# A change to a kernel

A Trainium2 kernel in raw Bass. Each change is traced through the code before it is run; then its result is given, and at the end why.

## The inputs

From the reference program:

~~~python
kernel_name = 'mk_decoder_preln_d1_seqx_r4_7a3bfb'
~~~

The reference program's inputs, by name, type and shape:

~~~text
x: float32 [32, 100, 256]
ctx_1024: float32 [32, 361, 256]
mask_SxS2_ik0: int32 [100, 361]
L0_attn_ln_w: float32 [256]
L0_attn_ln_b: float32 [256]
L0_attn_in_proj_w: float32 [1288, 256]
L0_attn_conv_w: float32 [768, 4]
L0_attn_conv_b: float32 [768]
L0_attn_A_log: float32 [8]
L0_attn_D: float32 [8]
L0_attn_dt_bias: float32 [8]
L0_attn_gamma: float32 [512]
L0_attn_out_proj_w: float32 [256, 512]
L0_xattn_Wq: float32 [16, 256, 16]
L0_xattn_Wk: float32 [16, 256, 16]
L0_xattn_Wv: float32 [16, 256, 16]
L0_xattn_Wo: float32 [256, 256]
L0_ffn_Wg: float32 [256, 8]
L0_ffn_W1: float32 [8, 256, 512]
L0_ffn_W2: float32 [8, 512, 256]
~~~

## The kernel

This version passes the check below. Parts that the changes do not touch are left out, as marked.

~~~python
from contextlib import ExitStack
import numpy as np
import concourse.bass as bass
from concourse import mybir
F32 = mybir.dt.float32
F32R = mybir.dt.float32r
I32 = mybir.dt.int32
ACT = mybir.ActivationFunctionType
ALU = mybir.AluOpType
AX = mybir.AxisListType
P = 128
SEQS, L, D = 32, 100, 256
# ... lines 13 to 35 left out
def mamba_block(nc, x_res, t, later, routing):
    with ExitStack() as ctx:
# ... lines 38 to 53 left out
        after = sb("after", [L, L])
# ... lines 55 to 169 left out
        def _(sp):
# ... lines 171 to 191 left out
            later.load(sp)
            routing.load(sp)
# ... lines 194 to 549 left out
PAIRS, PL = NH // 2, 2 * DK
TERMS = 3
QW = 256
MASKED = -1e30
class CrossConstants:
# ... lines 555 to 586 left out
    def load(self, sp):
        t = self.t
        loads = [
            (self.w_raw[:, 0], t["wk"].rearrange("(k p) n -> p k n", p=P)),
            (self.w_raw[:, 1], t["wv"].rearrange("(k p) n -> p k n", p=P)),
            (self.mask_raw[0:NH, :], t["mask"][0:NH, :]), (self.mask_raw[NH:NH + L, :], t["mask"]),
            (self.mask_row[:], t["mask"]), (self.pick_raw[:], t["pick"]), (self.place[:], t["place"]),
            (self.shift_raw[:], t["shift"]), (self.ident[:], t["ident"]),
            (self.wq[:], t["wq"].rearrange("(k p) n -> p k n", p=P)),
            (self.wo[:], t["wo"].rearrange("(k p) n -> p k n", p=P)),
        ]
        assert len(loads) == self.LOADS
        for dst, src in loads:
            sp.dma_start(dst, src).then_inc(self.loaded, 16)
        for n in range(2):
            self.load_context(sp, n, n)
# ... lines 603 to 634 left out
def cross_block(nc, x_res, x_out, constants, routing, split, key_turn, query_turn):
    with ExitStack() as ctx:
# ... lines 637 to 659 left out
        queries = pair("queries", [TERMS * PL, PAIRS, QW], F32R)
# ... lines 661 to 672 left out
        act_chi = sem("act_chi")
        p_clo = sem("p_clo")
# ... lines 675 to 678 left out
        pe_nt = sem("pe_nt")
        act_nt = sem("act_nt")
        pe_q = sem("pe_q")
        act_qhi = sem("act_qhi")
        v_q = sem("v_q")
        p_zero = sem("p_zero")
        k_out = sem("k_out")
        q_out = sem("q_out")
        kq_in = [sem(f"kq_in{i}") for i in range(2)]
        pe_k = sem("pe_k")
        act_khi = sem("act_khi")
        v_klo = sem("v_klo")
        pe_v = sem("pe_v")
        act_v = sem("act_v")
        pe_max = sem("pe_max")
        v_max = sem("v_max")
        pe_maxt = sem("pe_maxt")
        v_shift = sem("v_shift")
        pe_score = sem("pe_score")
        act_exp = sem("act_exp")
        pe_pv = sem("pe_pv")
        act_o = sem("act_o")
        pe_ot = sem("pe_ot")
        v_rden = sem("v_rden")
        v_on = sem("v_on")
        pe_ont = sem("pe_ont")
        act_ont = sem("act_ont")
        pe_wo = sem("pe_wo")
        v_x2 = sem("v_x2")
        STEPS = 2 * len(ROWS)
        NC = len(ROWS)
        TURNS = TERMS + 2 * TERMS
        KEY_TERM = (0, 1, 0)
        QUERY_TERM = (0, 0, 1)
        def after(m, p, k):
            return m + (p + k) // 2, (p + k) % 2
        def at(m, p):
            return 2 * m + p
        def pipeline(eng, prologue, sequence):
            prologue()
            for m in range(SEQS // 2):
                sequence(m, 0)
                sequence(m, 1)
        def q_psum():
            return psum[:, MISC, 0:KD * L].rearrange("p (k l) -> p k l", k=KD)
        max_t = psum[0:NH, O, NG * L:NG * L + L]
        def score_pairs(banks):
            return banks.rearrange("p (j q) -> p j q", q=QW)[:, :, 0:2 * L]
        def has(m, p, k):
            return type(m) is not int or 0 <= 2 * m + p + k < SEQS
        block = ctx.enter_context(nc.Block())
        @block.sync
        def _(sp):
            def load(m, p):
                constants.load_context(sp, at(m, p), p)
            def store_turn(m, p):
                n = at(m, p)
                if has(m, p, -2):
                    sp.wait_ge(kq_in[p], 16 * TURNS * m)
                sp.wait_ge(v_klo, KD * (n + 1))
                for term, src in enumerate((k_hi, k_lo)):
                    sp.dma_start(key_turn[p, term].rearrange("(k q) c -> q k c", q=P), src[:].bitcast(F32)
                                 ).then_inc(k_out, 16)
                sp.wait_ge(v_q, n + 1)
                for term, src in enumerate((q_hi, q_lo)):
                    sp.dma_start(query_turn[p, term].rearrange("(k q) l -> q k l", q=P), src[:].bitcast(F32)
                                 ).then_inc(q_out, 16)
            def load_turn(m, p):
                n = at(m, p)
                if has(m, p, -2):
                    sp.wait_ge(pe_score, STEPS * (n - 1))
                sp.wait_ge(k_out, 32 * (n + 1))
                for i in range(TERMS):
                    sp.dma_start(keys[p][PL * i:PL * (i + 1)].bitcast(F32),
                                 key_turn[p, KEY_TERM[i]].rearrange("(r i) c -> i r c", i=PL)).then_inc(kq_in[p], 16)
                sp.wait_ge(q_out, 32 * (n + 1))
                for i in range(TERMS):
                    for j in range(2):
                        rows = slice(PL * i + DK * j, PL * i + DK * (j + 1))
                        sp.dma_start(queries[p][rows, :, j * L:(j + 1) * L].bitcast(F32),
# ... lines 759 to 771 stand in the diff
                    m2, p2 = after(m, p, 2)
                    sp.wait_ge(act_chi, at(m2, p2) + 1)
                    sp.wait_ge(p_clo, at(m2, p2) + 1)
                    load(*after(m, p, 4))
                if has(m, p, 2):
                    store_turn(*after(m, p, 2))
                    load_turn(*after(m, p, 2))
                if has(m, p, -1):
                    mb, pb = after(m, p, -1)
                    sp.wait_ge(v_x2, at(mb, pb) + 1)
                    sp.dma_start(x_out[at(mb, pb)], x_res[:, at(mb, pb), :]).then_inc(x2_out, 16)
                s = at(m, p)
                if s % 2 and s < SEQS - 1:
                    weights.load(sp, s // 2 + 1)
                if s == SEQS - 1:
                    weights.keep(sp, weights.PIECES - 1)
            pipeline(sp, lambda: None, sequence)
            sp.wait_ge(v_x2, SEQS)
            sp.dma_start(x_out[SEQS - 1], x_res[:, SEQS - 1, :]).then_inc(x2_out, 16)
            sp.wait_ge(x2_out, 16 * SEQS)
            sp.wait_ge(weights.kept, 32 * weights.PIECES)
        @block.tensor
        def _(pe):
            pe.wait_ge(constants.ready, constants.steps)
            def split_product(out, a_hi, a_lo, b_hi, b_lo, start, stop):
                pe.matmul(out, a_hi, b_hi, start=start, stop=False)
                pe.matmul(out, a_lo, b_hi, start=False, stop=False)
                return pe.matmul(out, a_hi, b_lo, start=False, stop=stop)
            def norm_transposes(m, p):
                n = at(m, p)
                pe.wait_ge(v_norm, n + 1)
                if n >= 4:
                    pe.wait_ge(v_x2, n - 3)
                elif n >= 1:
                    pe.wait_ge(v_q, n)
                for k in range(KD):
                    last = pe.transpose(psum[:, MISC, k * L:(k + 1) * L], normed[p][:, k * P:(k + 1) * P],
                                        ident[0:L, 0:L])
                last.then_inc(pe_nt, 1)
            def project_q(m, p):
                pe.wait_ge(act_nt, at(m, p) + 1)
                for k in range(KD):
                    for d in range(KD):
                        last = pe.matmul(psum[:, MISC, k * L:(k + 1) * L], wq[:, d, k * P:(k + 1) * P],
                                         norm_t[:, d, :], start=d == 0, stop=d == KD - 1)
                last.then_inc(pe_q, 1)
            def project_k(m, p):
                n = at(m, p)
                pe.wait_ge(p_clo, n + 1)
                if n >= 2:
                    pe.wait_ge(v_max, NH * (n - 1))
                if n == 1:
                    pe.wait_ge(act_v, NC)
                for k in range(KD):
                    cols = slice(k * P, (k + 1) * P)
                    for d in range(KD):
                        last = split_product(psum[:, KV + k, 0:CP], w_hi[:, 0, d, cols], w_lo[:, 0, d, cols],
                                             ctx_hi[p][:, d, :], ctx_lo[p][:, d, :], d == 0, d == KD - 1)
                    last.then_inc(pe_k, 1)
            def project_v(m, p, c):
                n = at(m, p)
                if c < 2 and n == 0:
                    pe.wait_ge(v_klo, c + 1)
                elif c < 2 and has(m, p, 1):
                    pe.wait_ge(v_klo, KD * (n + 1) + c + 1)
                elif c < 2:
                    pe.wait_ge(v_max, NH * n)
                else:
                    pe.wait_ge(act_v, NC * n + 1)
                start, rows = ROWS[c]
                for d in range(KD):
                    last = split_product(psum[0:rows, KV + c % 2, 0:D], ctx_hi[p][:, d, start:start + rows],
                                         ctx_lo[p][:, d, start:start + rows], w_hi[:, 1, d, :], w_lo[:, 1, d, :],
                                         d == 0, d == KD - 1)
                last.then_inc(pe_v, 1)
            def max_scores(m, p, heads):
                n = at(m, p)
                for h in heads:
                    if h == 0:
                        pe.wait_ge(kq_in[p], 16 * TURNS * (m + 1))
# ... lines 852 to 858 left out
                    pe.matmul(psum[0:L, KV + (h + 1) % 2, 0:CP], queries[p][:, r, j * L:(j + 1) * L],
# ... lines 860 to 866 left out
            def scores(m, p, i, halves=(0, 1)):
# ... lines 868 to 872 left out
                for half in halves:
# ... lines 874 to 876 left out
                    for j in range(2):
                        pe.matmul(out[:, QW * j:QW * (j + 1)], keys[p][:, 2 * g + j, cols],
                                  queries[p][:, 2 * g + j, :], start=j == 0, stop=False)
# ... lines 880 to 992 left out
        def _(act):
            act.wait_ge(constants.ready, constants.steps)
            def split_context(m, p):
# ... lines 996 to 998 left out
                act.copy(ctx_hi[p][:], ctx_raw[p][:]).then_inc(act_chi, 1)
# ... lines 1000 to 1019 left out
                    "p (h d) -> p h d", h=NH)).then_inc(act_v, 1)
            def exps(m, p, i):
                n = at(m, p)
                pr, c = i // NC, i % NC
                rows = ROWS[c][1]
                act.wait_ge(pe_score, STEPS * n + i + 1)
                if c == 0 and has(m, p, -1):
                    act.wait_ge(pe_pv, 2 * n - 1 + pr)
                first = SCORE + 2 * (i % 2)
                act.activation(probs[pr][0:rows, c, :].rearrange("p (a b) -> p a b", b=2 * L),
                               score_pairs(psum[0:rows, first:first + 2, :].rearrange("p h q -> p (h q)")),
                               ACT.Exp).then_inc(act_exp, 1)
            def o_copy(m, p):
                n = at(m, p)
                act.wait_ge(pe_pv, 2 * (n + 1))
                if has(m, p, -1):
                    act.wait_ge(pe_ot, n)
                act.copy(o_t[:], psum[:, O, 0:NG * L].rearrange("p (g l) -> p g l", g=NG)).then_inc(act_o, 1)
            def on_copy(m, p):
                n = at(m, p)
                act.wait_ge(pe_ont, n + 1)
                act.copy(on_t[:], psum[:, MISC, 0:KD * L].rearrange("p (k l) -> p k l", k=KD)).then_inc(act_ont, 1)
            def prologue():
                split_context(0, 0)
                key_copy(0, 0)
                norm_copy(0, 0)
                queries_high(0, 0)
                split_context(0, 1)
                for c in range(NC):
                    value_copy(0, 0, c)
                key_copy(0, 1)
                norm_copy(0, 1)
                queries_high(0, 1)
                split_context(1, 0)
            def sequence(m, p):
                nxt = after(m, p, 1) if has(m, p, 1) else None
                prv = after(m, p, -1) if has(m, p, -1) else None
                aft = after(m, p, 2) if has(m, p, 2) else None
                if aft:
                    key_copy(*aft)
                    norm_copy(*aft)
                exps(m, p, 0)
                if aft:
                    queries_high(*aft)
                exps(m, p, 1)
                if nxt:
                    value_copy(*nxt, 0)
                    value_copy(*nxt, 1)
                routing.scalar_piece(act, at(m, p), psum[:, O, :])
                if nxt:
                    value_copy(*nxt, 2)
                exps(m, p, 2)
                if has(m, p, 3):
                    split_context(*after(m, p, 3))
                exps(m, p, 3)
                s = at(m, p)
                if s % 2 == 0:
                    weights.high(act, s // 2)
                if prv:
                    on_copy(*prv)
                exps(m, p, 4)
                exps(m, p, 5)
                if not nxt:
                    routing.shares(act, 6)
                o_copy(m, p)
            pipeline(act, prologue, sequence)
            on_copy(SEQS // 2 - 1, 1)
            for k in range(KD):
                routing.turned_copy(act, 7, k, psum[:, SCORE + k, :])
        @block.gpsimd
        def _(pool):
            pool.wait_ge(constants.ready, constants.steps)
            def split_context(m, p):
                n = at(m, p)
                pool.wait_ge(act_chi, n + 1)
                pool.tensor_tensor(ctx_lo[p][:], ctx_raw[p][:], ctx_hi[p][:].bitcast(F32), ALU.subtract
                                   ).then_inc(p_clo, 1)
            def power(m, p):
                pool.wait_ge(v_var, at(m, p) + 1)
                pool.tensor_tensor(rstd[:], var_eps[:], neg_half[:], ALU.pow).then_inc(p_rstd, 1)
# ... lines 1100 to 1109 stand in the diff
                if has(m, p, 3):
                    power(*after(m, p, 3))
                    split_context(*after(m, p, 3))
                s = at(m, p)
                if s % 2 == 0:
                    weights.low(pool, s // 2)
                if s < SEQS - 1:
                    routing.gpsimd_piece(pool, s)
                else:
                    routing.scatter(pool, 5, range(3, UNITS))
                    routing.scatter(pool, 6, range(0, 2))
                    routing.power(pool, 7)
                    routing.scatter(pool, 6, range(2, 4))
                    routing.power(pool, 8)
                    routing.scatter(pool, 6, range(4, UNITS))
            pipeline(pool, prologue, sequence)
        @block.vector
        def _(dve):
            dve.wait_ge(constants.ready, constants.steps)
            routing.set_up(dve)
            def statistics(m, p):
                n = at(m, p)
                dve.bn_stats(stats[:], x_res[:, n, :]).then_inc(v_ln, 1)
                wait_before(dve, idle[:, 0:1], [(v_ln, 2 * n + 1)])
                dve.bn_aggr(mean_var[:], stats[:]).then_inc(v_ln, 1)
                dve.wait_ge(v_ln, 2 * n + 2)
                dve.tensor_scalar(var_eps[:], mean_var[:, 1:2], EPS, None, ALU.add).then_inc(v_var, 1)
            def normalize(m, p):
                n = at(m, p)
                dve.wait_ge(p_rstd, n + 1)
                if has(m, p, -2):
                    dve.wait_ge(pe_nt, n - 1)
                dve.tensor_scalar(normed[p][:], x_res[:, n, :], mean_var[:, 0:1], rstd[:, 0:1], ALU.subtract,
                                  ALU.mult).then_inc(v_norm, 1)
            def key_low(m, p):
                n = at(m, p)
                for k in range(KD):
                    dve.wait_ge(act_khi, KD * n + k + 1)
                    if has(m, p, -1):
                        dve.wait_ge(k_out, 32 * n)
                    dve.tensor_tensor(k_lo[:, k, :], psum[:, KV + k, 0:CP], k_hi[:, k, :].bitcast(F32), ALU.subtract
                                      ).then_inc(v_klo, 1)
            def queries_low(m, p):
                n = at(m, p)
                dve.wait_ge(act_qhi, n + 1)
                if has(m, p, -1):
                    dve.wait_ge(q_out, 32 * n)
                dve.scalar_tensor_tensor(q_lo[:], q_psum(), 0.25, q_hi[:].bitcast(F32), ALU.mult, ALU.subtract
                                         ).then_inc(v_q, 1)
            def maxima(m, p, heads):
                n = at(m, p)
                for h in heads:
                    if h == 0 and has(m, p, -1):
                        dve.wait_ge(pe_maxt, n)
                    dve.wait_ge(pe_max, NH * n + h + 1)
                    dve.tensor_tensor_reduce(out=scored[h % 2][:], in0=psum[0:L, KV + (h + 1) % 2, 0:CP], in1=bias_row[:],
                                             scale=1.0, scalar=-3e38, op0=ALU.add, op1=ALU.max,
                                             accum_out=row_max[:, h:h + 1]).then_inc(v_max, 1)
            def place_shift(m, p):
                n = at(m, p)
                dve.wait_ge(pe_maxt, n + 1)
                if has(m, p, -2):
                    dve.wait_ge(pe_score, STEPS * (n - 1))
                dve.tensor_tensor(shift[p][0:NH, :].rearrange("h (j l) -> h j l", j=HG),
                                  bc_mid(max_t, HG), bc_last(place[:], L), ALU.mult
                                  ).then_inc(v_shift, 1)
            def normalize_o(m, p):
                n = at(m, p)
                src = psum[0:L, MISC, :].rearrange("l (h w) -> l h w", h=NH)
                dve.wait_ge(pe_ot, n + 1)
                dve.reciprocal(rden[:], src[:, :, DK]).then_inc(v_rden, 1)
                dve.wait_ge(v_rden, 2 * n + 1)
                dve.tensor_scalar(rden[:], rden[:], keep_row[:, 0:1], None, ALU.mult).then_inc(v_rden, 1)
                dve.wait_ge(v_rden, 2 * n + 2)
                dve.tensor_tensor(o_n[:], src[:, :, 0:DK], bc_last(rden[:], DK), ALU.mult).then_inc(v_on, 1)
            def residual(m, p):
                n = at(m, p)
                dve.wait_ge(pe_wo, n + 1)
                dve.tensor_tensor(x_res[:, n, :], psum[0:L, MISC, 0:D], x_res[:, n, :], ALU.add).then_inc(v_x2, 1)
            def prologue():
# ... lines 1190 to 1247 left out
class Routing:
# ... lines 1249 to 1262 left out
        self.before = sb("before", [L, L], BF16)
# ... lines 1264 to 1307 left out
    def load(self, sp):
        t = self.t
        for dst, src in ((self.wg[:], t["wg"].rearrange("(k p) e -> p k e", p=P)), (self.iota[:], t["iota"][0:L, :]),
                         (self.token[:], t["token"]), (self.before_raw[:], t["before"]),
                         (self.region_raw[:], t["region"]), (self.ident[:], t["ident"]),
                         (self.steps[:], t["block"])):
            sp.dma_start(dst, src).then_inc(self.loaded, 16)
        tiles = self.slots.rearrange("(j p) c -> p j c", p=P)
        n = SLOTS // P
        step = 67
        for j in range(0, n, step):
            sp.dma_start(tiles[:, j:j + step, :], t["empty"].unsqueeze(1).to_broadcast([P, step, ROW])
                         ).then_inc(self.emptied, 16)
        sp.dma_start(self.acc[TOKENS:, :], t["empty"][:, 0:D]).then_inc(self.emptied, 16)
        self.empties = 16 * (n // step + 1)
# ... lines 1323 to 1510 left out
class WeightSplit:
# ... lines 1512 to 1523 left out
    def load(self, sp, i):
        e, second = divmod(i, 2)
        if i:
            self.keep(sp, i - 1)
        src = self.t["w2" if second else "w1"][e].rearrange("(k p) n -> p k n", p=P)
        sp.dma_start(self.raw[:].rearrange("p (k n) -> p k n", k=src.shape[1]), src).then_inc(self.raw_in, 16)
# ... lines 1530 to 1888 left out
~~~

## The check

Each version is built for the chip and then run in the instruction-level simulator with its race detector on. The run must end, and the outputs must be finite and agree with the reference within bounds. A version can fail by a data race, a semaphore race, a deadlock, NaN or inf, wrong values, a read of memory that it has not written, or a refusal by the build. The simulator fills memory that was never written with NaN and refuses most reads of bytes that still belong to an earlier tile.

## Change 1, to the kernel above

~~~diff
--- before.py
+++ after.py
@@ -759,13 +759,12 @@
                                      query_turn[p, QUERY_TERM[i]].rearrange("(r j d) l -> j d r l", j=2, d=DK)[j]
                                      ).then_inc(kq_in[p], 16)
             for n in range(2):
+                store_turn(0, n)
+                sp.wait_ge(p_zero, n + 1)
+                load_turn(0, n)
                 sp.wait_ge(act_chi, n + 1)
                 sp.wait_ge(p_clo, n + 1)
                 load(1, n)
-                store_turn(0, n)
-                if n == 0:
-                    sp.wait_ge(p_zero, 2)
-                load_turn(0, n)
             weights.load(sp, 0)
             def sequence(m, p):
                 if has(m, p, 4):
@@ -1100,10 +1099,10 @@
             def prologue():
                 split_context(0, 0)
                 power(0, 0)
-                for i in range(2):
-                    pool.memset(queries[i][:].bitcast(F32), 0.0).then_inc(p_zero, 1)
+                pool.memset(queries[0][:].bitcast(F32), 0.0).then_inc(p_zero, 1)
                 power(0, 1)
                 split_context(0, 1)
+                pool.memset(queries[1][:].bitcast(F32), 0.0).then_inc(p_zero, 1)
                 power(1, 0)
                 split_context(1, 0)
             def sequence(m, p):
~~~

### Trace

1. Hunk one, sync prologue: for n = 0, 1, `store_turn(0, n)` and `load_turn(0, n)` move ahead of the `act_chi`/`p_clo` waits and `load(1, n)`. The single `p_zero >= 2` wait becomes `p_zero >= n + 1`. Touched: k_hi, k_lo, q_hi, q_lo, DRAM key_turn and query_turn, keys, queries, ctx_raw. Hunk two, Pool prologue: the loop of two memsets is unrolled. queries[0] is cleared after `power(0, 0)`, and queries[1] after `split_context(0, 1)`. No shape or index changes.

2. Which buffer does each `p_zero` value stand for? The increments, in Pool program order, are queries[0] -> 1 and queries[1] -> 2. Sync needs 1 before it writes queries[0] in `load_turn(0, 0)` and 2 before queries[1] in `load_turn(0, 1)`. The numbers match the buffers. Could the second memset raise the value to 1 first? The Trainium skill's GPSIMD page says an instruction completes only when all eight cores are done, and each core works through the stream in turn. The second memset therefore cannot finish before the first. Two Pool instructions also lie between them, one of which waits on `act_chi >= 2`.

3. Does any read of queries escape the later memset? PE `max_scores(0, 1)` waits `kq_in[1] >= 16 * TURNS` at h == 0. TURNS is 3 + 6 = 9, so the value is 144. Those nine DMAs are issued only after `p_zero >= 2`. The DMAs fill columns 0:L and L:2L of selected rows, and the rest stays zero from the memset. PE reads of queries[0] sit behind `kq_in[0] >= 144`, issued after `p_zero >= 1`. Both chains carry the zeros.

4. Does ctx_raw lose protection? `load(1, 0)` overwrites ctx_raw[0], read by the ScalarE copy and the Pool subtract. The two waits, act_chi >= 1 and p_clo >= 1, still stand directly before it. For n = 1 both values are 2. The body of `load_context` is left out; its calls keep their order and arguments.

5. Do the moved stores lean on the removed earlier waits? `store_turn(0, 0)` waits `v_klo >= KD` and `v_q >= 1`. VectorE `key_low` first waits `act_khi`, and `queries_low` waits `act_qhi`, so k_hi and q_hi are covered transitively. The context waits added nothing to those buffers. `store_turn(0, 1)` waits v_klo >= 2*KD and v_q >= 2.

6. Can trip n = 0 deadlock, now that `load(1, 0)` comes last? v_klo for n = 0 needs `key_copy(0, 0)` and `project_k(0, 0)`, which wants p_clo >= 1 from the first Pool instruction. v_q >= 1 needs p_rstd >= 1, from Pool's second, then v_norm, act_nt and act_qhi. ScalarE runs these before `split_context(0, 1)`, and context (0, 1) was loaded by `constants.load`. p_zero = 1 follows `power(0, 0)`. None of this consumes context n = 2. Sync passes and issues `load(1, 0)`.

7. Can trip n = 1 deadlock? v_klo = 2*KD needs `key_copy(0, 1)`, after the value copies of n = 0. `key_low(0, 1)` waits k_out >= 32 and `queries_low(0, 1)` waits q_out >= 32. Both come from the first store, already issued. p_zero = 2 follows Pool `split_context(0, 1)`, which waits act_chi >= 2; ScalarE reaches that after `queries_high(0, 0)`. PE `project_k(0, 1)` waits p_clo >= 2, raised before the moved memset. `power(0, 1)` precedes it too. If the unseen PE or VectorE prologue places score maxima of n = 0 in between, they need kq_in[0], whose loads are already issued. No cycle appears.

8. What of contexts 2 and 3? ScalarE `split_context(1, 0)` closes its prologue, and Pool's is also last; their load was issued in trip 0. Pool's preceding `power(1, 0)` waits v_var >= 3, a residual-input statistic with no context in it. Context 3 is loaded after `load_turn(0, 1)`, while ScalarE wants it in `sequence(0, 0)` through `has(m, p, 3)`. Sync then waits act_chi >= 3 for `load(2, 0)`, met from context 2.

9. Do DMA counts mix? `k_out >= 32` and `q_out >= 32` in `load_turn(0, 0)` each cover all two stores issued so far. Trip 1 adds its stores afterwards, for 64. kq_in stays split by parity. Middle trip m = 8, p = 0 (n = 16) uses the unchanged `sequence`, as does the last, s = 31; totals entering it are the same as before.

10. The riskiest new access is the DMA into queries[0] while queries[1] is not yet cleared. It is closed by `sp.wait_ge(p_zero, n + 1)` together with the Pool order. The PE and VectorE prologues are left out, leaving a small chance of a cycle. The forecast is that the check passes.

Verdict before the run: it passes the check (chance of passing: 90 in 100).

### Result

The version passed the check. It also gave the right result on a Trainium2 chip.

## Why change 1 passed

A near version read memory that it had not written, or went out of bounds:

~~~text
RuntimeError: Attempt to read data for sbuf tensor queries0 (id: 134) accessed memory that's potentially conflicting with
  - xbc0 (line 39, 
~~~

From that version to this one:

~~~diff
--- before.py
+++ after.py
@@ -761,6 +761,5 @@
             for n in range(2):
                 store_turn(0, n)
-                if n == 0:
-                    sp.wait_ge(p_zero, 2)
+                sp.wait_ge(p_zero, n + 1)
                 load_turn(0, n)
                 sp.wait_ge(act_chi, n + 1)
@@ -1101,8 +1100,8 @@
                 split_context(0, 0)
                 power(0, 0)
-                for i in range(2):
-                    pool.memset(queries[i][:, :, 2 * L:QW].bitcast(F32), 0.0).then_inc(p_zero, 1)
+                pool.memset(queries[0][:].bitcast(F32), 0.0).then_inc(p_zero, 1)
                 power(0, 1)
                 split_context(0, 1)
+                pool.memset(queries[1][:].bitcast(F32), 0.0).then_inc(p_zero, 1)
                 power(1, 0)
                 split_context(1, 0)
~~~

The easiest place to break is the part of `queries` that no DMA fills. `load_turn` writes rows `PL * i + DK * j` to `PL * i + DK * (j + 1)` only in columns `j * L:(j + 1) * L`. For those rows the other half of columns 0 to 199 is never loaded, nor are columns 200 to 255.

The tensor engine reads them all: `max_scores` uses `queries[p][:, r, j * L:(j + 1) * L]` and `scores` uses `queries[p][:, 2 * g + j, :]`. Only `pool.memset(queries[0][:].bitcast(F32), 0.0)` and its twin for `queries[1]` write the unloaded blocks.

The near version cleared just `2 * L:QW`, columns 200 to 255. The other half of each row group kept bytes of an earlier tensor, and the message names `queries0` against `xbc0`. It prints no instruction; the reader was likely the first such matmul.

A whole-tile clear also overlaps the bytes that the DMAs write, so the clear must come first. The Pool order raises `p_zero` to 1 for `queries[0]` and 2 for `queries[1]`, and `sp.wait_ge(p_zero, n + 1)` stands before each `load_turn(0, n)`. The matmuls then wait for `kq_in[p]` at 144. The rule comes from the code and the message: every byte a matmul reads must have been written in this tensor's life.

The trace in hindsight. The forecast was right. Step 3 decided it, with step 2: "the rest stays zero from the memset" is exactly what the near version lost, and the `p_zero` values match the buffers. The recount holds: 3 + 6 = 9 DMAs, 144 on `kq_in`, 32 then 64 on `k_out`, `v_var` at 3 for `power(1, 0)`, and `act_chi` at 3 before `load(2, 0)`.

Step 3 did not spell out that each row group leaves the other half of columns 0 to 199 to the memset. Step 10 named the wait and the Pool order, not the width of the clear, as the risk. Steps 4 and 7 rested partly on left-out lines (`load_context`, the tensor and vector prologues). The pass settles the deadlock doubt for this version.

To carry over. When a change moves or narrows a memset under DMAs that fill only blocks of a tile, list the blocks each row group leaves unwritten against what the matmuls read, and check that the wait before each fill matches that buffer's own clear.
